# A change to a kernel

A Trainium2 kernel in raw Bass. Each change is traced through the code before it is run; then its result is given, and at the end why.

## The inputs

From the reference program:

~~~python
kernel_name = 'mk_macaron_d1_jaxref_r4_e87e2b'
~~~

The reference program's inputs, by name, type and shape:

~~~text
L0_attn_x: float32 [16, 512, 256]
L0_attn_Wq: float32 [256, 1024]
L0_attn_bq: float32 [1024]
L0_attn_Wkv: float32 [256, 2048]
L0_attn_bkv: float32 [2048]
L0_attn_Wo: float32 [1024, 256]
L0_attn_bo: float32 [256]
L0_ffn_slot_query: float32 [1, 16, 256]
L0_ffn_d_Wq: float32 [256, 256]
L0_ffn_d_Wk: float32 [256, 256]
L0_ffn_d_Wv: float32 [256, 256]
L0_ffn_d_Wo: float32 [256, 256]
L0_ffn_d_bq: float32 [256]
L0_ffn_d_bk: float32 [256]
L0_ffn_d_bv: float32 [256]
L0_ffn_d_bo: float32 [256]
L0_ffn_c_Wq: float32 [256, 256]
L0_ffn_c_Wk: float32 [256, 256]
L0_ffn_c_Wv: float32 [256, 256]
L0_ffn_c_Wo: float32 [256, 256]
L0_ffn_c_bq: float32 [256]
L0_ffn_c_bk: float32 [256]
L0_ffn_c_bv: float32 [256]
L0_ffn_c_bo: float32 [256]
L0_ffn_e_ln_g: float32 [16, 256]
L0_ffn_e_ln_b: float32 [16, 256]
L0_ffn_e_W1: float32 [16, 256, 1024]
L0_ffn_e_b1: float32 [16, 1024]
L0_ffn_e_Wg: float32 [16, 256, 1024]
L0_ffn_e_bg: float32 [16, 1024]
L0_ffn_e_W2: float32 [16, 1024, 256]
L0_ffn_e_b2: float32 [16, 256]
~~~

## The kernel

This version passes the check below. Parts that the changes do not touch are left out, as marked.

~~~python
from contextlib import ExitStack
import numpy as np
import concourse.bass as bass
from concourse import mybir
F32 = mybir.dt.float32
F32R = mybir.dt.float32r
BF16 = mybir.dt.bfloat16
ALU = mybir.AluOpType
ACT = mybir.ActivationFunctionType
AX = mybir.AxisListType
P = 128
B, S, D = 16, 512, 256
TT = S // P
DC = D // P
FH, FDH = 16, 16
NS = 16
HS = FH * NS
HPC = P // FDH
NE, F = 16, 1024
FK = F // P
AH, ADH = 16, 64
AW = AH * ADH
PAIRS = AH // 2
QUAD = 32
# ... lines 25 to 27 left out
    def __init__(self, sem, per, credit=0):
        self.sem, self.per, self.credit = sem, per, credit
    def at(self, j, n):
        assert n + self.credit >= 1 or not isinstance(j, int) or j * self.per + n + self.credit >= 1
        return j * self.per + (n + self.credit)
# ... lines 33 to 35 left out
def bcast(ap, axis, n):
    shape = list(ap.shape)
    return ap.unsqueeze(axis).broadcast_to(shape[:axis] + [n] + shape[axis:])
# ... lines 39 to 44 left out
        sb = lambda n, sh: s.enter_context(nc.sbuf_tensor(n, sh, F32))
        wq, wkT = sb("su_wq", [P, DC, D]), sb("su_wkT", [P, DC, D])
        sqT, bq, bk = sb("su_sqT", [P, DC, NS]), sb("su_bq", [P, DC]), sb("su_bk", [P, DC])
# ... lines 48 to 117 left out
    body(0, first=True)
# ... lines 119 to 123 left out
    for w, src, bias, bsrc, at in ((ring.w1, io["e_W1"], ring.b1, io["e_b1"], w_in[0]), (ring.wg, io["e_Wg"], ring.bg, io["e_bg"], w_in[1])):
# ... lines 125 to 128 left out
def dispatch_phase(nc, io, g, sem, f, x_dram, at_all, ring, w_in):
# ... lines 130 to 133 left out
    NB = 4
# ... lines 135 to 137 left out
    score_mm, max_s, bias_s, exp_s, recip_s, p_s = (
        c("score_mm", DC, DC), c("max", DC), c("bias", DC), c("exp", DC, DC), c("recip", 1), c("p", DC))
    pt_mm, pt_s, at_mm, at_s = c("pt_mm", 2, 4), c("pt", 2, 2), c("at_mm", 1, NB), c("at", 1, 2)
    with ExitStack() as s:
        sb = lambda nm, sh: s.enter_context(nc.sbuf_tensor(name(nm), sh, F32))
        pb = lambda nm, sh: s.enter_context(nc.psum_tensor(name(nm), sh, F32))
        xin, xn = sb("b_x", [P, 2, TT, D]), sb("b_xn", [P, NB, TT, D])
# ... lines 145 to 147 left out
        nmax, ebias, sums, rinv = (sb(x, [P, DC]) for x in ("b_nmax", "b_ebias", "b_sums", "b_rinv"))
        prob, probT = sb("b_prob", [P, 2, DC, S]), sb("b_probT", [P, TT, HS])
        ps_xt, ps_s = pb("ps_xt", [P, DC, S]), pb("ps_s", [P, DC, S])
        ps_pt, ps_at = pb("ps_pt", [P, TT, HS]), pb("ps_at", [P, 2, DC, HS])
# ... lines 152 to 227 left out
            def transpose_x(v):
                pe.wait_ge(xn_s.sem, xn_s.at(v.u, TT))
                pe.wait_ge(xt_s.sem, xt_s.at(v.u, 0))
                for c in range(DC):
                    for i in range(TT):
                        last = nc.tensor.transpose(ps_xt[:, c, i * P:(i + 1) * P],
                                                   xn[:, v.i, i, c * P:(c + 1) * P], g.ident[:])
                    last.then_inc(xt_mm.sem, 1)
            def scores(v):
                pe.wait_ge(xt_s.sem, xt_s.at(v.u, DC))
                pe.wait_ge(exp_s.sem, exp_s.at(v.u, 0))
                for m in range(DC):
                    for c in range(DC):
                        last = nc.tensor.matmul(ps_s[:, m, :], g.G[:, c, m * P:(m + 1) * P], xnT[:, c, :],
                                                start=(c == 0), stop=(c == DC - 1))
                    last.then_inc(score_mm.sem, 1)
# ... lines 244 to 283 left out
            def exps(v, m):
                act.wait_ge(pt_mm.sem, pt_mm.at(v.u, -2))
                act.wait_ge(bias_s.sem, bias_s.at(v.u, m + 1))
                nc.scalar.activation(prob[:, v.par, m, :], ps_s[:, m, :], ACT.Exp, bias=ebias[:, m:m + 1],
                                     accum_out=sums[:, m:m + 1]).then_inc(exp_s.sem, 1)
# ... lines 289 to 308 left out
    one = lambda x: sem(n(x))
    c = lambda x, per: Count(sem(n(x)), per)
    NP = NE // 2
    R = 2 * QUAD
    tab_in, padded, rows_s, v_mm, v_s, o_mm, o_s = (one(x) for x in ("tab", "pad", "rows", "v_mm", "v", "o_mm", "o"))
# ... lines 314 to 316 left out
    ugT_mm, ugT_s, y_mm, y_s, yT_mm, on_s = c("ugT_mm", 1), c("ugT", 1), c("y_mm", 1), c("y", 1), c("yT_mm", 1), c("on", 1)
    kv_mm, kv_s, bk_s = one("kv_mm"), one("kv"), one("bk")
    with ExitStack() as s:
        sb = lambda nm, sh: s.enter_context(nc.sbuf_tensor(name(nm), sh, F32))
        pb = lambda nm, sh: s.enter_context(nc.psum_tensor(name(nm), sh, F32))
        sq, bo = sb("t_sq", [P, 2, D]), sb("t_bo", [P, D])
        gT, bT, b2T = (sb(x, [P, DC, NE]) for x in ("t_gT", "t_bT", "t_b2T"))
        cwk, cwv = sb("t_cwk", [P, DC, D]), sb("t_cwv", [P, DC, D])
        bk, bv, bk4 = sb("t_bk", [P, DC]), sb("t_bv", [P, DC]), sb("t_bk4", [P, DC])
# ... lines 326 to 330 left out
        oT, onT = sb("t_oT", [P, DC, NE, B]), sb("t_onT", [P, DC, NE, B])
# ... lines 332 to 542 left out
def combine_phase(nc, io, g, sem, f, x_dram, out_dram, kT, vT):
# ... lines 544 to 546 left out
    W, NB = 2, 4
    NK = 2 * B // NB
    tab_in, half_s = sem(n("tab")), sem(n("half"))
# ... lines 550 to 553 left out
    xt_mm, xt_s, s_mm, s1_s, o_mm, pt_s = (c(x, 1, 1) for x in ("xt_mm", "xt", "s_mm", "s1", "o_mm", "pt"))
    nm_s, nmr_s = c("nm", 1), c("nmr", 1)
    max_s, sub_s, exp_s, sum_s, rec_s, p_s, xb_s = (c(x, 1) for x in ("max", "sub", "exp", "sum", "rec", "p", "xb"))
    pt_mm, o_s = c("pt_mm", 1, 2), c("o", 1, NB)
# ... lines 558 to 561 left out
    with ExitStack() as s:
        sb = lambda nm, sh: s.enter_context(nc.sbuf_tensor(name(nm), sh, F32))
        pb = lambda nm, sh: s.enter_context(nc.psum_tensor(name(nm), sh, F32))
        bq, bo, boh = sb("t_bq", [P, DC, P]), sb("t_bo", [P, W, D]), sb("t_boh", [P, W, D])
        xin, xb, xo = sb("b_x", [P, NB, W, D]), sb("b_xb", [P, NB, W, D]), sb("b_xo", [P, 2, W, D])
# ... lines 567 to 571 left out
        s1, prob = sb("b_s1", [P, W, HS]), sb("b_prob", [P, 2, W, HS])
# ... lines 573 to 575 left out
        ps_s, ps_pt, ps_o = pb("ps_s", [P, W, HS]), pb("ps_pt", [P, DC, W * P]), pb("ps_o", [P, 2, W, D])
# ... lines 577 to 579 left out
        def _(sp):
# ... lines 581 to 608 left out
        def _(dve):
# ... lines 610 to 633 left out
            def result(v):
                dve.wait_ge(o_mm.sem, o_mm.at(v.u, 1))
                dve.wait_ge(xb_s.sem, xb_s.at(v.u, 1))
                dve.wait_ge(out_s[v.p].sem, out_s[v.p].at(v.j, 0))
                nc.vector.scalar_tensor_tensor(xo[:, v.p], ps_o[:, v.p], 0.5, xb[:, v.i], ALU.mult, ALU.add)\
                    .then_inc(o_s.sem, 1)
# ... lines 640 to 655 left out
        def _(pool):
            pool.wait_ge(half_s, 1)
            def blocks(v):
# ... lines 659 to 681 left out
        def _(pe):
# ... lines 683 to 705 left out
            def transpose_x(v):
                pe.wait_ge(xn_s.sem, xn_s.at(v.u, W))
                pe.wait_ge(xt_s.sem, xt_s.at(v.u, 0))
                for ch in range(DC):
                    for i in range(W):
                        last = nc.tensor.transpose(ps_xt[:, ch, i * P:(i + 1) * P], xn[:, i, ch * P:(ch + 1) * P], g.ident[:])
                last.then_inc(xt_mm.sem, 1)
            def scores(v):
                pe.wait_ge(xt_s.sem, xt_s.at(v.u, 1))
                pe.wait_ge(g_s.sem, g_s.at(v.j, 1))
                pe.wait_ge(s1_s.sem, s1_s.at(v.u, 0))
                for i in range(W):
                    for ch in range(DC):
                        last = nc.tensor.matmul(ps_s[:, i, :], xnT[:, ch, i * P:(i + 1) * P], G[:, v.jp, ch, :],
                                                start=(ch == 0), stop=(ch == DC - 1))
                last.then_inc(s_mm.sem, 1)
# ... lines 722 to 762 left out
        def _(act):
# ... lines 764 to 774 left out
            def values(v):
                act.wait_ge(gu_mm.sem, gu_mm.at(v.j, 2))
                nc.scalar.copy(U[:, v.jp], ps_u[:]).then_inc(g_s.sem, 1)
# ... lines 778 to 784 left out
            def exps(v):
                act.wait_ge(sub_s.sem, sub_s.at(v.u, 1))
                act.wait_ge(pt_mm.sem, pt_mm.at(v.u, -1))
                nc.scalar.activation(prob[:, v.p], s1[:], ACT.Exp).then_inc(exp_s.sem, 1)
            def copy_p(v):
                act.wait_ge(pt_mm.sem, pt_mm.at(v.u, 1))
                act.wait_ge(o_mm.sem, o_mm.at(v.u, 0))
                nc.scalar.copy(pT[:], ps_pt[:]).then_inc(pt_s.sem, 1)
            def body(k, first=False, last=False):
                for i in range(NB):
# ... lines 795 to 803 left out
                    else:
# ... lines 805 to 809 left out
                        exps(unit(k, i))
# ... lines 811 to 818 left out
def attention_phase(nc, io, g, sem, x_dram, out_dram, ffn_sems):
    NP = PAIRS
    WIDTH = [S - kb * P for kb in range(TT)]
    OFF = {}
    TURNS = (None, ((0, 1), (0, 3)), ((0, 2), (1, 2)), ((1, 1), (1, 3)), ((0, 0),), ((1, 0),))
    at = 0
    for turn in TURNS[1:]:
        for hk in turn:
# ... lines 827 to 845 stand in the diff
    PLACE = [slice(o, o + (qt + 1) * P) for qt, o in enumerate((0, 128, 384, 768))]
    def need(eng, cnt, j, value):
        if isinstance(j, int) and j * cnt.per + value + cnt.credit <= 0:
            return
        eng.wait_ge(cnt.sem, cnt.at(j, value))
    def need_held(eng, cnt, j, value):
        if isinstance(j, int) and j * cnt.per + value + cnt.credit <= 0:
            return
        hold(g, eng, cnt.sem, cnt.at(j, value))
    class Slot:
        def __init__(self, j, p, first, last):
            self.j, self.p, self.first, self.last = j, p, first, last
# ... lines 858 to 865 stand in the diff
                slot(Slot(j, p, False, False))
            for p in range(LEAD):
                slot(Slot(j + 1, p, False, False))
        for p in range(LEAD, NP + LEAD):
            slot(Slot(B - 1, p, False, True))
    with ExitStack() as s:
        sb = lambda nm, sh, dt=F32: s.enter_context(nc.sbuf_tensor(n(nm), sh, dt))
        pb = lambda nm, sh: s.enter_context(nc.psum_tensor(n(nm), sh, F32))
        w_parts = {w: [sb(f"w{w}_{x}", [P, 2048], F32R) for x in ("hi", "lo")] for w in ("q", "k", "v", "o")}
# ... lines 875 to 897 stand in the diff
        block = s.enter_context(nc.Block())
        def products(ps, lhs, rhs):
            terms = [(a, b, ch) for a, b in ((0, 0), (0, 1), (1, 0)) for ch in range(len(lhs[0]))]
            for i, (a, b, ch) in enumerate(terms):
                last = nc.tensor.matmul(ps, lhs[a][ch], rhs[b][ch], start=(i == 0), stop=(i == len(terms) - 1))
            return last
        @block.sync
        def _(sp):
            tiles = lambda dram, j: dram[j].rearrange("(i p) d -> p i d", p=P)
            sp.dma_start(xin[:], tiles(x_dram, 0)).then_inc(x_in.sem, 16)
            def weights(i, w):
                sp.dma_start(w_stage[i].rearrange("p (c n) -> p c n", c=PAIRS if w == "o" else DC),
                             io["a_W" + w].rearrange("(c p) n -> p c n", p=P)).then_inc(w_in[i], 16)
# ... lines 911 to 941 stand in the diff
                if p == NP + OUT0 - 1:
                    need_held(sp, xo_s, j, NP)
                    sp.dma_start(tiles(out_dram, j), xout[:]).then_inc(out_s.sem, 16)
            program(sp, slot)
            sp.wait_ge(out_s.sem, out_s.at(B - 1, 16))
# ... lines 947 to 962 stand in the diff
                nc.gpsimd.tensor_tensor(xres[:, i, :], xres[:, i, :], bo[:], ALU.add).then_inc(xb_s.sem, 1)
# ... lines 964 to 978 stand in the diff
            dve.sem_inc(xo_s.sem, 1)
            def weight_low(i):
                dve.wait_ge(w_hi, i + 1)
                hi, lo = w_parts["qkvo"[i]]
                nc.vector.tensor_tensor(lo[:], w_stage[i], hi[:].bitcast(F32), ALU.subtract).then_inc(w_lo, 1)
            def moments(j):
                dve.wait_ge(x_in.sem, x_in.at(j, 16))
                layernorm_stats(nc, g, dve, xin, stats, mv, TT, stats_s, mom_s, j)
            def normalise(j):
                dve.wait_ge(rstd_s.sem, rstd_s.at(j, 1))
                for i in range(TT):
                    nc.vector.tensor_scalar(xin[:, i, :], xin[:, i, :], mv[:, i, 0:1], rstd[:, i:i + 1],
                                            ALU.subtract, ALU.mult).then_inc(xn_s.sem, 1)
# ... lines 992 to 1006 stand in the diff
                dve.wait_ge(wo_mm.sem, wo_mm.at(j, w + 1))
                if grp % 4 == 0:
                    dve.wait_ge(xb_s.sem, xb_s.at(j, TT * (w // NP + 1)))
# ... lines 1010 to 1044 stand in the diff
                nc.vector.tensor_tensor(oT[1][:, at[0], at[1], :], on[:], oT[0][:, at[0], at[1], :].bitcast(F32), ALU.subtract)\
# ... lines 1046 to 1083 stand in the diff
            normalise(0)
            dve.wait_ge(tab_in, 16 * 7)
            nc.vector.tensor_scalar(bqs[:], bq[:], ADH ** -0.5, None, ALU.mult).then_inc(bqs_s, 1)
# ... lines 1087 to 1092 stand in the diff
            act.sem_inc(out_s.sem, 16)
            def weight_high(i):
                act.wait_ge(w_in[i], 16)
                nc.scalar.copy(w_parts["qkvo"[i]][0][:], w_stage[i]).then_inc(w_hi, 1)
# ... lines 1097 to 1168 stand in the diff
            for i in range(2, 4):
                weight_high(i)
            act.wait_ge(bqs_s, 1)
            program(act, slot)
        @block.tensor
# ... lines 1174 to 1303 stand in the diff
    def __init__(self, sb):
        self.w1, self.wg = sb("w1", [P, 2, 2, DC, F]), sb("wg", [P, 2, 2, DC, F])
        self.w2 = sb("w2", [P, 2, 2, FK, D])
# ... lines 1307 to 1309 left out
def macaron_block(nc, io):
    sems = ExitStack()
    with sems, ExitStack() as s:
# ... lines 1313 to 1317 left out
        sb = lambda nm, sh: s.enter_context(nc.sbuf_tensor("sh_" + nm, sh, F32))
        g = Shared()
        g.ident, g.blkmask = sb("ident", [P, P]), sb("blkmask", [P, P])
        g.mhalf = sb("mhalf", [P, TT])
        g.G, g.cb = sb("G", [P, DC, HS]), sb("cb", [P, DC])
        g.wv_pad, g.bv_pad = sb("wv_pad", [P, DC, FH, QUAD]), sb("bv_pad", [P, 4])
        g.wo_pad = sb("wo_pad", [P, 4, D])
# ... lines 1325 to 1329 left out
        with nc.Block() as block:
            @block.gpsimd
            def _(pool):
# ... lines 1333 to 1335 left out
        def ffn(f, src, dst):
            with ExitStack() as t:
                kT = t.enter_context(nc.sbuf_tensor(f"ffn{f}_kT", [P, DC, NS, B], F32))
                vT = t.enter_context(nc.sbuf_tensor(f"ffn{f}_vT", [P, DC, NS, B], F32))
                with ExitStack() as u:
                    at_all = u.enter_context(nc.sbuf_tensor(f"ffn{f}_at", [P, DC, HS, B], F32))
                    ring = ExpertRing(lambda n, sh: u.enter_context(nc.sbuf_tensor(f"ffn{f}_{n}", sh, F32)))
                    w_in = [[sem(f"ex_{w}_in{i}") for i in range(2)] for w in ("w1", "wg", "w2")]
# ... lines 1344 to 1350 left out
def _rotary_order():
    half = ADH // 2
    return np.concatenate([np.arange(0, 16), half + np.arange(0, 16), np.arange(16, 32), half + np.arange(16, 32)])
def _rotary_tables():
    inv = (np.float32(1.0) / np.float32(10000.0) ** (np.arange(0, ADH, 2, dtype=np.float32) / np.float32(ADH))).astype(np.float32)
# ... lines 1356 to 1358 left out
    cos, sin = np.cos(ang)[:, freq].T, np.sin(ang)[:, freq].T * sign[:, None]
    return (np.ascontiguousarray(np.tile(t, (2, 1)).astype(np.float32)) for t in (cos, sin))
def kernel(**inputs):
# ... lines 1362 to 1365 left out
    cols = lambda v: np.ascontiguousarray(v.reshape(-1, P).T)
    rows = lambda v: np.ascontiguousarray(np.broadcast_to(v, (P,) + v.shape))
    byexp = lambda v: np.ascontiguousarray(v.reshape(NE, DC, P).transpose(2, 1, 0))
    pairs = lambda v: np.ascontiguousarray(np.broadcast_to(v[:, None, :], (NE, QUAD, F)).reshape(NE // 2, 2 * QUAD, F))
    order = _rotary_order()
    perm = lambda v: np.ascontiguousarray(v.reshape(-1, AH, ADH)[:, :, order].reshape(v.shape))
    cos, sin = _rotary_tables()
    bv_pad = np.zeros((4, 4, QUAD), np.float32)
    bv_pad[:, :, :FDH] = a["d_bv"].reshape(4, 4, FDH)
    wk, wv = a["a_Wkv"][:, :AW], a["a_Wkv"][:, AW:]
# ... lines 1376 to 1395 left out
    io = {k: nc.dram_tensor("in_" + k, v.shape, mybir.dt.from_np(v.dtype), kind="ExternalInput").ap() for k, v in arrays.items()}
# ... lines 1397 to 1400 left out
~~~

## The check

Each version is built for the chip and then run in the instruction-level simulator with its race detector on. The run must end, and the outputs must be finite and agree with the reference within bounds. A version can fail by a data race, a semaphore race, a deadlock, NaN or inf, wrong values, a read of memory that it has not written, or a refusal by the build. The simulator fills memory that was never written with NaN and refuses most reads of bytes that still belong to an earlier tile.

## Change 1, to the kernel above

~~~diff
--- before.py
+++ after.py
@@ -827,19 +827,20 @@
             OFF[hk] = at
             at += WIDTH[hk[1]]
     FULL = sum(WIDTH)
-    X_LOAD, X_STATS, X_TURN, XRES, OUT0, LEAD = 4, 5, 6, 1, 4, 4
+    X_LOAD, X_TURN, XRES, OUT0, LEAD = 4, 5, 1, 4, 4
+    UNITS = (((3, 0),), ((2, 0),), ((1, 0), (0, 2 * P)))
     n = lambda x: f"att_{x}"
     c = lambda x, per, credit=0: Count(sem(n(x)), per, credit)
     one = lambda x: sem(n(x))
-    tab_in, w_hi, w_lo, bqs_s = (one(x) for x in ("tab", "w_hi", "w_lo", "bqs"))
+    tab_in, w_hi, w_lo, bqs_s, bo_mm, bo_s = (one(x) for x in ("tab", "w_hi", "w_lo", "bqs", "bo_mm", "bo"))
     w_in = [one(f"w{w}_in") for w in "qkvo"]
     x_in, xres_in, out_s = c("x_in", 16), c("xres_in", 16), c("out", 16, 16)
     stats_s, mom_s, veps_s, rstd_s, xn_s = c("stats", TT), c("moments", TT), c("veps", 1), c("rstd", 1), c("xn", TT)
     xt_mm, xhi_s, xlo_s = c("xt_mm", DC), c("xhi", DC), c("xlo", DC)
-    z_mm, z_s, swap_s, sin_s, sum_s, hi_s, lo_s = (
-        [c(f"{x}_{w}", per * NP) for w in "qk"]
-        for x, per in (("z_mm", 1), ("z", 1), ("swap", 128), ("sin", 1), ("sum", 1), ("hi", 1), ("lo", 1)))
-    s_mm, mask_s, max_s, exp_s, rec_s = c("s_mm", 4 * NP), c("mask", 4 * NP), c("max", 4 * NP), c("exp", 8 * NP), c("rec", NP)
+    z_mm, z_s, sin_s, sum_s, hi_s, lo_s = ([c(f"{x}_{w}", NP) for w in "qk"] for x in ("z_mm", "z", "sin", "sum", "hi", "lo"))
+    swap_s = [c(f"swap{i}", 64 * NP) for i in range(2)]
+    s_mm, mask_s, max_s, exp_s = c("s_mm", 3 * NP), c("mask", 3 * NP), c("max", 4 * NP), c("exp", 8 * NP)
+    inv_s, rec_s = c("inv", NP), c("rec", NP)
     pt_mm, pta_s, ptv_s, pv_mm = c("pt_mm", 6 * NP), c("pta", 4 * NP), c("ptv", 2 * NP), c("pv_mm", NP)
     on_s, ohi_s, olo_s = c("on", NP), c("ohi", NP), c("olo", NP)
     v_mm, v_s, wo_mm, xb_s, xo_s = c("v_mm", NP), c("v", NP), c("wo_mm", NP, 1), c("xb", TT), c("xo", NP, 1)
@@ -858,8 +859,16 @@
             self.at = p % NP
         def has(self, q):
             return (q >= 0 or not self.first) and (q < NP or not self.last)
+        def values(self):
+            if self.at == X_TURN:
+                return [u for u in (self.p + 1, self.p + 2) if self.has(u)]
+            if self.at == X_TURN + 1:
+                return []
+            return [self.p + 1] if self.has(self.p + 1) else []
+        def output(self):
+            return self.p >= OUT0 or not self.first
     def program(eng, slot):
-        for p in range(-1, LEAD):
+        for p in range(-2, LEAD):
             slot(Slot(0, p, True, False))
         with eng.Fori(0, B - 1) as j:
             for p in range(LEAD, NP):
@@ -875,23 +884,28 @@
         split = lambda w: [t[:].rearrange("p (c n) -> p c n", c=(PAIRS if w == "o" else DC)) for t in w_parts[w]]
         wq, wk, wv, wo = (split(w) for w in ("q", "k", "v", "o"))
         cos, sin = sb("cos", [P, S]), sb("sin", [P, S])
-        bq, bqs, bk = sb("bq", [P, PAIRS]), sb("bqs", [P, PAIRS]), sb("bk", [P, PAIRS])
-        bv, bo = sb("bv", [P, AW]), sb("bo", [P, D])
+        bq, bqs, bk, bvc = (sb(x, [P, PAIRS]) for x in ("bq", "bqs", "bk", "bvc"))
+        bo = sb("bo", [P, D])
         masked = sb("masked", [P, P], BF16)
         xin, xres, acc, xout = (sb(x, [P, TT, D]) for x in ("x", "xres", "acc", "xout"))
         stats, mv, veps, rstd = sb("st", [P, TT, 6]), sb("mv", [P, TT, 2]), sb("ve", [P, TT]), sb("rs", [P, TT])
         xT = [sb(f"xT_{x}", [P, DC, S], F32R) for x in ("hi", "lo")]
         v = sb("v_sb", [P, 2, TT, 2 * P])
-        z, zs = sb("z_sb", [P, 2, S]), sb("zs", [P, 2, S])
+        z, zs = sb("z_sb", [P, 2, 2, S]), sb("zs", [P, 2, 2, S])
         qk = [[sb(f"{w}T_{x}", [P, 2, S], F32R) for x in ("hi", "lo")] for w in "qk"]
         prob = sb("prob", [P, 2, 2, FULL])
-        nmax, sums, rinv = sb("nmax", [P, 2, TT, 2]), sb("sums", [P, 2, TT, 2]), sb("rinv", [P, TT, 2, ADH])
+        nmax, sums = sb("nmax", [P, 2, TT, 2]), sb("sums", [P, 2, TT, 2])
+        rsum, rinv = sb("rsum", [P, TT, 2]), sb("rinv", [P, TT, 2, ADH])
         probT = sb("probT", [P, 2 * FULL])
         R, on = sb("R", [P, 2, S]), sb("on", [P, S])
         oT = [sb(f"oT_{x}", [P, 2, 2, S], F32R) for x in ("hi", "lo")]
         ps_s = [pb(f"ps_s{i}", [P, 2, S]) for i in range(2)]
         ps_z = [pb(f"ps_z{i}", [P, S]) for i in range(2)]
-        ps_pt, ps_pv = pb("ps_pt", [P, S]), pb("ps_pv", [P, S])
+        ps_p = [pb(f"ps_p{i}", [P, S]) for i in range(2)]
+        turn_bank = lambda p, k: ps_p[(p + k) % 2]
+        mix_bank = lambda p: ps_p[p % 2]
+        v_bank = lambda u: ps_z[1 if u % NP == X_TURN + 2 else 0]
+        out_bank = lambda w: ps_z[0 if (w + OUT0) % NP == X_TURN else 1]
         flat = prob[:].rearrange("p a h n -> p (a h n)")
         w_stage = [flat[:, 0:2048], flat[:, 2048:4096], v[:].rearrange("p a t n -> p (a t n)"), probT[:, 0:2048]]
         of_head = lambda hh: slice(hh * ADH, (hh + 1) * ADH)
@@ -911,31 +925,29 @@
             for i, w in enumerate("qk"):
                 weights(i, w)
             for dst, src in ((bq[:], io["a_bq"]), (bk[:], io["a_bk"]), (cos[:], io["cos"]), (sin[:], io["sin"]),
-                             (masked[:], io["masked"]), (bv[:], io["a_bv"]), (bo[:], io["a_bo"])):
+                             (masked[:], io["masked"]), (bo[:], io["a_bo"])):
                 sp.dma_start(dst, src).then_inc(tab_in, 16)
+            sp.dma_start(bvc[:], io["a_bv"][0].rearrange("(q p) -> p q", p=P), allow_slow_non_contiguous=True).then_inc(tab_in, 16)
             for i, w in enumerate("vo"):
                 weights(2 + i, w)
             for h in ffn_sems:
                 sp.sem_clear(h)
-            def swap(j, p, i):
-                need_held(sp, z_s[i], j, p + 1)
+            def swap(j, u):
+                for part in z_s:
+                    need_held(sp, part, j, u + 1)
                 for at in range(0, P, 32):
                     for a, b in ((at, at + 16), (at + 16, at)):
-                        sp.dma_start(zs[a:a + 16, i, :], z[b:b + 16, i, :]).then_inc(swap_s[i].sem, 16)
+                        sp.dma_start(zs[a:a + 16, u % 2], z[b:b + 16, u % 2]).then_inc(swap_s[u % 2].sem, 16)
             def slot(t):
                 j, p = t.j, t.p
-                if t.at == NP - 1 and t.has(p + 1):
-                    swap(j, p + 1, 0)
-                if t.has(p + 1):
-                    swap(j, p + 1, 1)
-                if t.at != X_TURN and t.has(p + 2):
-                    swap(j, p + 2, 0)
                 if p == XRES:
                     need_held(sp, xo_s, j, 2 - NP)
                     sp.dma_start(xres[:], tiles(x_dram, j)).then_inc(xres_in.sem, 16)
                 if p == X_LOAD and not t.last:
                     need_held(sp, xt_mm, j, DC)
                     sp.dma_start(xin[:], tiles(x_dram, j + 1)).then_inc(x_in.sem, 16)
+                if t.has(p + 2):
+                    swap(j, p + 2)
                 if p == OUT0 - 1 and not t.first:
                     need_held(sp, xo_s, j, 0)
                     sp.dma_start(tiles(out_dram, j - 1), xout[:]).then_inc(out_s.sem, 16)
@@ -947,16 +959,18 @@
         @block.gpsimd
         def _(pool):
             pool.wait_ge(tab_in, 16 * 7)
-            def rotate(j, p, i):
-                pool.wait_ge(swap_s[i].sem, swap_s[i].at(j, 128 * (p + 1)))
-                nc.gpsimd.tensor_tensor(z[:, i, :], z[:, i, :], cos[:], ALU.mult)
-                nc.gpsimd.tensor_tensor(zs[:, i, :], zs[:, i, :], sin[:], ALU.mult).then_inc(sin_s[i].sem, 1)
-                pool.wait_ge(sin_s[i].sem, sin_s[i].at(j, p + 1))
-                nc.gpsimd.tensor_tensor(z[:, i, :], z[:, i, :], zs[:, i, :], ALU.add).then_inc(sum_s[i].sem, 1)
-            def key_low(j, p):
-                pool.wait_ge(hi_s[1].sem, hi_s[1].at(j, p + 1))
+            def rotate(j, u, i):
+                m = u % 2
+                if i == 1:
+                    pool.wait_ge(swap_s[m].sem, swap_s[m].at(j, 128 * (u // 2 + 1)))
+                nc.gpsimd.tensor_tensor(z[:, m, i, :], z[:, m, i, :], cos[:], ALU.mult)
+                nc.gpsimd.tensor_tensor(zs[:, m, i, :], zs[:, m, i, :], sin[:], ALU.mult).then_inc(sin_s[i].sem, 1)
+                pool.wait_ge(sin_s[i].sem, sin_s[i].at(j, u + 1))
+                nc.gpsimd.tensor_tensor(z[:, m, i, :], z[:, m, i, :], zs[:, m, i, :], ALU.add).then_inc(sum_s[i].sem, 1)
+            def key_low(j, u):
+                pool.wait_ge(hi_s[1].sem, hi_s[1].at(j, u + 1))
                 hi, lo = qk[1]
-                nc.gpsimd.tensor_tensor(lo[:, p % 2, :], z[:, 1, :], hi[:, p % 2, :].bitcast(F32), ALU.subtract)\
+                nc.gpsimd.tensor_tensor(lo[:, u % 2, :], z[:, u % 2, 1, :], hi[:, u % 2, :].bitcast(F32), ALU.subtract)\
                     .then_inc(lo_s[1].sem, 1)
             def residual(j, i):
                 pool.wait_ge(xres_in.sem, xres_in.at(j, 16))
@@ -964,15 +978,16 @@
             def slot(t):
                 j, p = t.j, t.p
                 if t.has(p + 1):
+                    rotate(j, p + 1, 1)
                     rotate(j, p + 1, 0)
-                    rotate(j, p + 1, 1)
                     key_low(j, p + 1)
                 if p in (XRES + 1, XRES + 2):
                     for i in range(2):
                         residual(j, 2 * (p - XRES - 1) + i)
-                if p == X_STATS and not t.last:
+                if p == X_LOAD and not t.last:
                     layernorm_rstd(nc, g, pool, mv, veps, rstd, TT, mom_s, veps_s, rstd_s, j + 1)
             layernorm_rstd(nc, g, pool, mv, veps, rstd, TT, mom_s, veps_s, rstd_s, 0)
+            pool.wait_ge(bo_s, 1)
             program(pool, slot)
         @block.vector
         def _(dve):
@@ -992,15 +1007,8 @@
             def x_low(j):
                 for ch in range(DC):
                     dve.wait_ge(xhi_s.sem, xhi_s.at(j, ch + 1))
-                    nc.vector.tensor_tensor(xT[1][:, ch, :], ps_z[ch][:], xT[0][:, ch, :].bitcast(F32), ALU.subtract)\
+                    nc.vector.tensor_tensor(xT[1][:, ch, :], ps_z[1 - ch][:], xT[0][:, ch, :].bitcast(F32), ALU.subtract)\
                         .then_inc(xlo_s.sem, 1)
-            def values(j, u):
-                ch, half = u // 2, u % 2
-                need(dve, pv_mm, j, 2 * (ch - 2) + 2)
-                dve.wait_ge(v_mm.sem, v_mm.at(j, u + 1))
-                cols = slice((ch % 4) * 2 * P, (ch % 4 + 1) * 2 * P)
-                nc.vector.tensor_tensor(v[:, ch % 2, 2 * half:2 * half + 2, :], ps_z[1][:].rearrange("p (t n) -> p t n", t=2),
-                                        bcast(bv[:, cols], 1, 2), ALU.add).then_inc(v_s.sem, 1)
             def result(j, w):
                 grp, half = w // 2, w % 2
                 t = slice(2 * half, 2 * half + 2)
@@ -1010,35 +1018,37 @@
                 if grp % 4 == 3:
                     dve.wait_ge(out_s.sem, out_s.at(j, 16 * (w // NP)))
                 dst, src = (xout if grp % 4 == 3 else acc), (xres if grp % 4 == 0 else acc)
-                nc.vector.tensor_tensor(dst[:, t, :], ps_z[1][:].rearrange("p (t d) -> p t d", t=2), src[:, t, :], ALU.add)\
+                nc.vector.tensor_tensor(dst[:, t, :], out_bank(w)[:].rearrange("p (t d) -> p t d", t=2), src[:, t, :], ALU.add)\
                     .then_inc(xo_s.sem, 1)
-            def query_low(j, p):
-                dve.wait_ge(hi_s[0].sem, hi_s[0].at(j, p + 1))
+            def query_low(j, u):
+                dve.wait_ge(hi_s[0].sem, hi_s[0].at(j, u + 1))
                 hi, lo = qk[0]
-                nc.vector.tensor_tensor(lo[:, p % 2, :], z[:, 0, :], hi[:, p % 2, :].bitcast(F32), ALU.subtract)\
+                nc.vector.tensor_tensor(lo[:, u % 2, :], z[:, u % 2, 0, :], hi[:, u % 2, :].bitcast(F32), ALU.subtract)\
                     .then_inc(lo_s[0].sem, 1)
             def largest(j, p, i):
-                qt, ps = TT - 1 - i, ps_s[i % 2]
-                diagonal = ps[:, :, qt * P:(qt + 1) * P]
-                dve.wait_ge(s_mm.sem, s_mm.at(j, 4 * p + i + 1))
-                nc.vector.tensor_tensor(diagonal, diagonal, bcast(masked[:], 1, 2), ALU.add).then_inc(mask_s.sem, 1)
-                dve.wait_ge(mask_s.sem, mask_s.at(j, 4 * p + i + 1))
-                nc.vector.tensor_reduce(nmax[:, p % 2, qt, :], ps[:, :, 0:(qt + 1) * P], AX.X, ALU.max, negate=True)\
-                    .then_inc(max_s.sem, 1)
+                ps, tiles = ps_s[(3 * p + i) % 2], UNITS[i]
+                (qt, at), blocks = tiles[0], len(tiles)
+                diagonal = ps[:, :, at + qt * P:at + (qt + blocks) * P].rearrange("p h (b k) -> p h b k", k=P)
+                dve.wait_ge(s_mm.sem, s_mm.at(j, 3 * p + i + 1))
+                nc.vector.tensor_tensor(diagonal, diagonal, bcast(bcast(masked[:], 1, blocks), 1, 2), ALU.add).then_inc(mask_s.sem, 1)
+                dve.wait_ge(mask_s.sem, mask_s.at(j, 3 * p + i + 1))
+                for qt, at in tiles:
+                    nc.vector.tensor_reduce(nmax[:, p % 2, qt, :], ps[:, :, at:at + (qt + 1) * P], AX.X, ALU.max, negate=True)\
+                        .then_inc(max_s.sem, 1)
             def reciprocals(j, p):
                 dve.wait_ge(exp_s.sem, exp_s.at(j, 8 * p + 8))
-                need(dve, pt_mm, j, 6 * (p - 1) + 1)
-                nc.vector.reciprocal(rinv[:], bcast(sums[:, p % 2], 3, ADH)).then_inc(rec_s.sem, 1)
+                need(dve, rec_s, j, p)
+                nc.vector.reciprocal(rsum[:], sums[:, p % 2]).then_inc(inv_s.sem, 1)
             def copy_pt(j, p, k):
                 need(dve, pv_mm, j, p)
                 dve.wait_ge(pt_mm.sem, pt_mm.at(j, 6 * p + k + 1))
                 a = OFF[TURNS[k][0]]
-                nc.vector.tensor_copy(probT[:, a:a + S], ps_pt[:]).then_inc(ptv_s.sem, 1)
+                nc.vector.tensor_copy(probT[:, a:a + S], turn_bank(p, k)[:]).then_inc(ptv_s.sem, 1)
             def divide(j, p):
                 dve.wait_ge(pv_mm.sem, pv_mm.at(j, p + 1))
                 dve.wait_ge(pta_s.sem, pta_s.at(j, 4 * p + 1))
                 need(dve, ohi_s, j, p)
-                nc.vector.tensor_tensor(on[:], ps_pv[:], R[:, p % 2, :], ALU.mult).then_inc(on_s.sem, 1)
+                nc.vector.tensor_tensor(on[:], mix_bank(p)[:], R[:, p % 2, :], ALU.mult).then_inc(on_s.sem, 1)
             def low_part(j, p):
                 dve.wait_ge(ohi_s.sem, ohi_s.at(j, p + 1))
                 at = (p // 2) % 2, p % 2
@@ -1046,38 +1056,31 @@
                     .then_inc(olo_s.sem, 1)
             def slot(t):
                 j, p = t.j, t.p
+                if t.has(p):
+                    largest(j, p, 0)
                 if t.has(p - 1):
                     reciprocals(j, p - 1)
                 if t.has(p):
-                    largest(j, p, 0)
+                    largest(j, p, 1)
+                if t.has(p - 2):
+                    divide(j, p - 2)
+                if p == X_TURN + 1 and not t.last:
+                    x_low(j + 1)
                 if p == X_TURN and not t.last:
                     normalise(j + 1)
-                if t.has(p - 2):
-                    divide(j, p - 2)
-                if t.has(p):
-                    largest(j, p, 1)
-                if t.at != NP - 1 and t.has(p + 1):
-                    query_low(j, p + 1)
                 if t.has(p - 2):
                     low_part(j, p - 2)
                 if t.has(p - 1):
                     copy_pt(j, p - 1, 1)
+                    copy_pt(j, p - 1, 3)
                 if t.has(p):
                     largest(j, p, 2)
-                if t.at == NP - 1 and t.has(p + 1):
+                if t.has(p + 1):
                     query_low(j, p + 1)
-                if t.has(p + 1):
-                    values(j, p + 1)
-                if p == X_STATS and not t.last:
+                if t.output():
+                    result(j, p - OUT0)
+                if p == X_LOAD and not t.last:
                     moments(j + 1)
-                if t.has(p - 1):
-                    copy_pt(j, p - 1, 3)
-                if p >= OUT0 or not t.first:
-                    result(j, p - OUT0)
-                if t.has(p):
-                    largest(j, p, 3)
-                if p == X_TURN and not t.last:
-                    x_low(j + 1)
             moments(0)
             for i in range(2):
                 weight_low(i)
@@ -1087,6 +1090,8 @@
             x_low(0)
             for i in range(2, 4):
                 weight_low(i)
+            dve.wait_ge(bo_mm, 1)
+            nc.vector.tensor_tensor(bo[:], ps_p[0][:, 0:D], bo[:], ALU.add).then_inc(bo_s, 1)
             program(dve, slot)
         @block.scalar
         def _(act):
@@ -1097,72 +1102,83 @@
             def x_high(j):
                 for ch in range(DC):
                     act.wait_ge(xt_mm.sem, xt_mm.at(j, ch + 1))
-                    nc.scalar.copy(xT[0][:, ch, :], ps_z[ch][:]).then_inc(xhi_s.sem, 1)
-            def evacuate(j, p, i):
-                act.wait_ge(z_mm[i].sem, z_mm[i].at(j, p + 1))
-                need(act, lo_s[i], j, p)
-                at = p % NP
-                nc.scalar.activation(z[:, i, :], ps_z[0][:], ACT.Identity, bias=(bqs, bk)[i][:, at:at + 1],
+                    nc.scalar.copy(xT[0][:, ch, :], ps_z[1 - ch][:]).then_inc(xhi_s.sem, 1)
+            def evacuate(j, u, i):
+                act.wait_ge(z_mm[i].sem, z_mm[i].at(j, u + 1))
+                need(act, lo_s[i], j, u - 1)
+                at = u % NP
+                nc.scalar.activation(z[:, u % 2, i, :], ps_z[i][:], ACT.Identity, bias=(bqs, bk)[i][:, at:at + 1],
                                      scale=(ADH ** -0.5, 1.0)[i]).then_inc(z_s[i].sem, 1)
-            def high(j, p, i):
-                act.wait_ge(sum_s[i].sem, sum_s[i].at(j, p + 1))
-                need(act, s_mm, j, 4 * (p - 1))
-                nc.scalar.copy(qk[i][0][:, p % 2, :], z[:, i, :]).then_inc(hi_s[i].sem, 1)
-            def exps(j, p, i):
-                qt = TT - 1 - i
+            def high(j, u, i):
+                act.wait_ge(sum_s[i].sem, sum_s[i].at(j, u + 1))
+                need(act, s_mm, j, 3 * (u - 1))
+                nc.scalar.copy(qk[i][0][:, u % 2, :], z[:, u % 2, i, :]).then_inc(hi_s[i].sem, 1)
+            def exps(j, p, qt):
+                i = min(TT - 1 - qt, 2)
+                ps, at = ps_s[(3 * p + i) % 2], dict(UNITS[i])[qt]
                 need(act, pt_mm, j, 6 * (p - 1))
-                act.wait_ge(max_s.sem, max_s.at(j, 4 * p + i + 1))
+                act.wait_ge(max_s.sem, max_s.at(j, 4 * p + (1, 2, 4)[i]))
                 for hh in range(2):
-                    nc.scalar.activation(prob[:, p % 2, hh, PLACE[qt]], ps_s[i % 2][:, hh, 0:(qt + 1) * P], ACT.Exp,
+                    nc.scalar.activation(prob[:, p % 2, hh, PLACE[qt]], ps[:, hh, at:at + (qt + 1) * P], ACT.Exp,
                                          bias=nmax[:, p % 2, qt, hh:hh + 1],
                                          accum_out=sums[:, p % 2, qt, hh:hh + 1]).then_inc(exp_s.sem, 1)
+            def spread(j, p):
+                act.wait_ge(inv_s.sem, inv_s.at(j, p + 1))
+                need(act, pt_mm, j, 6 * (p - 1) + 1)
+                nc.scalar.copy(rinv[:], bcast(rsum[:], 3, ADH)).then_inc(rec_s.sem, 1)
+            def values(j, u):
+                ck, half = u // 2, u % 2
+                act.wait_ge(v_mm.sem, v_mm.at(j, u + 1))
+                need(act, pv_mm, j, 2 * (ck - 2) + 2)
+                nc.scalar.copy(v[:, ck % 2, 2 * half:2 * half + 2, :], v_bank(u)[:].rearrange("p (t n) -> p t n", t=2))\
+                    .then_inc(v_s.sem, 1)
             def copy_r(j, p):
                 need(act, on_s, j, p - 1)
                 act.wait_ge(pt_mm.sem, pt_mm.at(j, 6 * p + 1))
-                nc.scalar.copy(R[:, p % 2, :], ps_pt[:]).then_inc(pta_s.sem, 1)
+                nc.scalar.copy(R[:, p % 2, :], turn_bank(p, 0)[:]).then_inc(pta_s.sem, 1)
             def copy_pt(j, p, k):
                 need(act, pv_mm, j, p)
                 act.wait_ge(pt_mm.sem, pt_mm.at(j, 6 * p + k + 1))
                 a = OFF[TURNS[k][0]]
-                nc.scalar.copy(probT[:, a:a + S], ps_pt[:]).then_inc(pta_s.sem, 1)
+                nc.scalar.copy(probT[:, a:a + S], turn_bank(p, k)[:]).then_inc(pta_s.sem, 1)
             def high_part(j, p):
                 act.wait_ge(on_s.sem, on_s.at(j, p + 1))
                 need(act, wo_mm, j, 2 * (p // 2) - 2)
                 nc.scalar.copy(oT[0][:, (p // 2) % 2, p % 2, :], on[:]).then_inc(ohi_s.sem, 1)
             def slot(t):
                 j, p = t.j, t.p
-                if t.at == NP - 1 and t.has(p + 1):
-                    evacuate(j, p + 1, 0)
-                if t.has(p + 1):
-                    evacuate(j, p + 1, 1)
+                if p == X_TURN + 1 and not t.last:
+                    x_high(j + 1)
                 if t.has(p):
-                    exps(j, p, 0)
-                if t.at != NP - 1 and t.has(p + 1):
-                    high(j, p + 1, 0)
+                    exps(j, p, 3)
+                if t.has(p - 1):
+                    spread(j, p - 1)
+                if t.has(p):
+                    exps(j, p, 2)
                 if t.has(p - 2):
                     high_part(j, p - 2)
+                if t.has(p + 2):
+                    evacuate(j, p + 2, 0)
                 if t.has(p - 1):
                     copy_r(j, p - 1)
-                if t.has(p):
-                    exps(j, p, 1)
-                if t.at == NP - 1 and t.has(p + 1):
-                    high(j, p + 1, 0)
-                if t.at != X_TURN and t.has(p + 2):
-                    evacuate(j, p + 2, 0)
-                if t.has(p):
-                    exps(j, p, 2)
-                if t.has(p - 1):
-                    copy_pt(j, p - 1, 2)
+                if t.has(p + 2):
+                    evacuate(j, p + 2, 1)
                 if t.has(p + 1):
                     high(j, p + 1, 1)
                 if t.has(p - 1):
+                    copy_pt(j, p - 1, 2)
+                for u in t.values():
+                    values(j, u)
+                if t.has(p + 1):
+                    high(j, p + 1, 0)
+                if t.has(p):
+                    exps(j, p, 1)
+                if t.has(p - 1):
                     copy_pt(j, p - 1, 4)
                 if t.has(p):
-                    exps(j, p, 3)
+                    exps(j, p, 0)
                 if t.has(p - 1):
                     copy_pt(j, p - 1, 5)
-                if p == X_TURN and not t.last:
-                    x_high(j + 1)
             for i in range(2):
                 weight_high(i)
             x_high(0)
@@ -1174,130 +1190,148 @@
         def _(pe):
             pe.sem_inc(wo_mm.sem, 1)
             pe.wait_ge(tab_in, 16 * 7)
-            def transpose_x(j):
+            def transpose_x(j, first=False):
                 pe.wait_ge(xn_s.sem, xn_s.at(j, TT))
-                need(pe, z_s[1], j, 0)
-                need(pe, xo_s, j, X_TURN - OUT0 + 1 - NP)
                 for ch in range(DC):
+                    if not first:
+                        cnt, value = ((v_s, 0), (xo_s, X_TURN - OUT0 + 1 - NP))[ch]
+                        pe.wait_ge(cnt.sem, cnt.at(j, value))
                     for i in range(TT):
-                        last = nc.tensor.transpose(ps_z[ch][:, i * P:(i + 1) * P], xin[:, i, ch * P:(ch + 1) * P], g.ident[:])
+                        last = nc.tensor.transpose(ps_z[1 - ch][:, i * P:(i + 1) * P], xin[:, i, ch * P:(ch + 1) * P], g.ident[:])
                     last.then_inc(xt_mm.sem, 1)
-            def project(j, p, i):
-                at = p % NP
-                if i == 1:
-                    need(pe, z_s[0], j, p + 1)
-                elif at == 0:
-                    pe.wait_ge(xlo_s.sem, xlo_s.at(j, DC * (p // NP + 1)))
+            def output_bias():
+                pe.wait_ge(w_in[3], 16)
+                raw = w_stage[3].rearrange("p (c n) -> p c n", c=PAIRS)
+                for q in range(PAIRS):
+                    last = nc.tensor.matmul(ps_p[0][:, 0:D], bvc[:, q:q + 1].broadcast_to([P, P]), raw[:, q, :],
+                                            start=(q == 0), stop=(q == PAIRS - 1))
+                last.then_inc(bo_mm, 1)
+            def project(t, u, i):
+                j, at = t.j, u % NP
+                if at == 0:
+                    pe.wait_ge(xlo_s.sem, xlo_s.at(j, DC * (u // NP + 1)))
+                elif i == 0:
+                    if at == 1:
+                        need(pe, z_s[0], j, u)
+                    else:
+                        need(pe, v_s, j, u - 1)
                 else:
-                    need(pe, z_s[1], j, p)
+                    need(pe, xo_s, j, u - 2 - OUT0)
+                    if t.first:
+                        need(pe, z_s[1], j, u)
                 w = (wq, wk)[i]
-                products(ps_z[0][:], [[part[:, ch, at * P:(at + 1) * P] for ch in range(DC)] for part in w],
+                products(ps_z[i][:], [[part[:, ch, at * P:(at + 1) * P] for ch in range(DC)] for part in w],
                          [[part[:, ch, :] for ch in range(DC)] for part in xT]).then_inc(z_mm[i].sem, 1)
-            def values(j, u):
-                ck, half = u // 2, u % 2
-                if u % NP == 0:
-                    pe.wait_ge(xlo_s.sem, xlo_s.at(j, DC * (u // NP + 1)))
-                else:
-                    need(pe, xo_s, j, u - 1 - OUT0)
+            def values(t, u, half):
+                ck, side, second = u // 2, u % 2, v_bank(u) is ps_z[1]
+                if half == 0:
+                    part = z_s[1 if second else 0]
+                    pe.wait_ge(part.sem, part.at(t.j, u + (1 if second else 2) if t.has(u + 1) else u + 1))
                 cols = slice((ck % 4) * 2 * P, (ck % 4 + 1) * 2 * P)
-                for k in range(2):
-                    at = slice((2 * half + k) * P, (2 * half + k + 1) * P)
-                    out = products(ps_z[1][:, k * 2 * P:(k + 1) * 2 * P], [[part[:, ch, at] for ch in range(DC)] for part in xT],
-                                   [[part[:, ch, cols] for ch in range(DC)] for part in wv])
-                out.then_inc(v_mm.sem, 1)
+                at = slice((2 * side + half) * P, (2 * side + half + 1) * P)
+                out = products(v_bank(u)[:, half * 2 * P:(half + 1) * 2 * P], [[part[:, ch, at] for ch in range(DC)] for part in xT],
+                               [[part[:, ch, cols] for ch in range(DC)] for part in wv])
+                if half == 1:
+                    out.then_inc(v_mm.sem, 1)
             def scores(j, p, i):
-                qt, ps = TT - 1 - i, ps_s[i % 2]
+                ps = ps_s[(3 * p + i) % 2]
                 if i == 0:
                     for part in lo_s:
                         pe.wait_ge(part.sem, part.at(j, p + 1))
-                need(pe, exp_s, j, 8 * p + 2 * i - 2)
-                wide = max((qt + 1) * P, 2 * P)
+                need(pe, exp_s, j, 8 * p + (-4, 0, 2)[i])
                 q, k = qk
-                for m, (a, b) in enumerate(((0, 0), (0, 1), (1, 0))):
-                    for hh in range(2):
-                        last = nc.tensor.matmul(ps[:, hh, 0:wide], q[a][of_head(hh), p % 2, qt * P:(qt + 1) * P],
-                                                k[b][of_head(hh), p % 2, 0:wide], start=(m == 0), stop=(m == 2))
+                for qt, at in UNITS[i]:
+                    wide = max((qt + 1) * P, 2 * P)
+                    for m, (a, b) in enumerate(((0, 0), (0, 1), (1, 0))):
+                        for hh in range(2):
+                            last = nc.tensor.matmul(ps[:, hh, at:at + wide], q[a][of_head(hh), p % 2, qt * P:(qt + 1) * P],
+                                                    k[b][of_head(hh), p % 2, 0:wide], start=(m == 0), stop=(m == 2))
                 last.then_inc(s_mm.sem, 1)
             def spread_sums(j, p):
                 pe.wait_ge(rec_s.sem, rec_s.at(j, p + 1))
-                need(pe, pta_s, j, 4 * p)
                 for qt in range(TT):
-                    last = nc.tensor.transpose(ps_pt[:, qt * P:(qt + 1) * P], rinv[:, qt].rearrange("p h e -> p (h e)"), g.ident[:])
+                    last = nc.tensor.transpose(turn_bank(p, 0)[:, qt * P:(qt + 1) * P], rinv[:, qt].rearrange("p h e -> p (h e)"), g.ident[:])
                 last.then_inc(pt_mm.sem, 1)
             def transposes(j, p, k):
                 if k == 1:
-                    pe.wait_ge(exp_s.sem, exp_s.at(j, 8 * p + 8))
-                if k in (2, 4):
-                    pe.wait_ge(ptv_s.sem, ptv_s.at(j, 2 * p + k // 2))
+                    need(pe, on_s, j, p)
+                elif k in (2, 4):
+                    pe.wait_ge(pta_s.sem, pta_s.at(j, 4 * p + k // 2))
                 else:
-                    pe.wait_ge(pta_s.sem, pta_s.at(j, 4 * p + (k + 1) // 2))
+                    pe.wait_ge(ptv_s.sem, ptv_s.at(j, 2 * p + (k - 1) // 2))
                 at = 0
                 for hh, kb in TURNS[k]:
                     for qt in range(kb, TT):
-                        last = nc.tensor.transpose(ps_pt[:, at:at + P], prob[:, p % 2, hh, PLACE[qt]][:, kb * P:(kb + 1) * P], g.ident[:])
+                        last = nc.tensor.transpose(turn_bank(p, k)[:, at:at + P], prob[:, p % 2, hh, PLACE[qt]][:, kb * P:(kb + 1) * P], g.ident[:])
                         at += P
                 last.then_inc(pt_mm.sem, 1)
             def mix(j, p):
                 pe.wait_ge(pta_s.sem, pta_s.at(j, 4 * p + 4))
                 pe.wait_ge(ptv_s.sem, ptv_s.at(j, 2 * p + 2))
                 pe.wait_ge(v_s.sem, v_s.at(j, 2 * (p // 2) + 2))
-                need(pe, on_s, j, p)
                 for kb in range(TT):
                     for hh in range(2):
                         col = (p % 2) * P + hh * ADH
-                        last = nc.tensor.matmul(ps_pv[of_head(hh), kb * P:S], v[:, (p // 2) % 2, kb, col:col + ADH],
+                        last = nc.tensor.matmul(mix_bank(p)[of_head(hh), kb * P:S], v[:, (p // 2) % 2, kb, col:col + ADH],
                                                 probT[:, OFF[hh, kb]:OFF[hh, kb] + WIDTH[kb]], start=(kb == 0), stop=(kb == TT - 1))
                 last.then_inc(pv_mm.sem, 1)
-            def output(j, w, values_before):
+            def output(t, w, k):
                 grp, half = w // 2, w % 2
-                pe.wait_ge(olo_s.sem, olo_s.at(j, 2 * grp + 2))
-                if values_before:
-                    pe.wait_ge(v_s.sem, v_s.at(j, w + OUT0 + 2))
-                else:
-                    pe.wait_ge(xo_s.sem, xo_s.at(j, w))
-                for k in range(2):
-                    at = slice((2 * half + k) * P, (2 * half + k + 1) * P)
-                    pairs = [(2 * grp + m) % NP for m in range(2)]
-                    out = products(ps_z[1][:, k * D:(k + 1) * D], [[part[:, grp % 2, m, at] for m in range(2)] for part in oT],
-                                   [[part[:, q, :] for q in pairs] for part in wo])
-                out.then_inc(wo_mm.sem, 1)
+                if k == 0:
+                    pe.wait_ge(olo_s.sem, olo_s.at(t.j, 2 * grp + 2))
+                    if t.at == X_TURN or t.last and t.p == X_TURN + 1:
+                        pe.wait_ge(v_s.sem, v_s.at(t.j, t.p + 2))
+                    elif t.last and t.p > X_TURN + 1:
+                        pe.wait_ge(xo_s.sem, xo_s.at(t.j, w))
+                    else:
+                        pe.wait_ge(z_s[1].sem, z_s[1].at(t.j, t.p + 3))
+                at = slice((2 * half + k) * P, (2 * half + k + 1) * P)
+                pairs = [(2 * grp + m) % NP for m in range(2)]
+                out = products(out_bank(w)[:, k * D:(k + 1) * D], [[part[:, grp % 2, m, at] for m in range(2)] for part in oT],
+                               [[part[:, q, :] for q in pairs] for part in wo])
+                if k == 1:
+                    out.then_inc(wo_mm.sem, 1)
             def slot(t):
                 j, p = t.j, t.p
+                first_value, turned, out = t.values()[0:1], t.has(p - 1), t.output()
                 if t.has(p):
                     scores(j, p, 0)
-                if t.at == NP - 1 and t.has(p + 1):
-                    project(j, p + 1, 0)
-                if t.has(p + 1):
-                    project(j, p + 1, 1)
+                    scores(j, p, 1)
                 if t.has(p - 2):
                     mix(j, p - 2)
-                if t.has(p):
-                    scores(j, p, 1)
-                if t.has(p - 1):
+                if t.has(p + 2):
+                    project(t, p + 2, 0)
+                if turned:
                     spread_sums(j, p - 1)
-                if t.at != X_TURN and t.has(p + 2):
-                    project(j, p + 2, 0)
-                if t.has(p - 1):
+                if t.has(p + 2):
+                    project(t, p + 2, 1)
+                if turned:
                     transposes(j, p - 1, 1)
+                for u in first_value:
+                    values(t, u, 0)
+                if turned:
+                    transposes(j, p - 1, 2)
+                for u in first_value:
+                    values(t, u, 1)
+                if turned:
+                    transposes(j, p - 1, 3)
+                for u in t.values()[1:]:
+                    for half in range(2):
+                        values(t, u, half)
                 if t.has(p):
                     scores(j, p, 2)
-                if t.has(p + 1):
-                    values(j, p + 1)
-                if t.has(p - 1):
-                    transposes(j, p - 1, 2)
-                if p >= OUT0 or not t.first:
-                    output(j, p - OUT0, t.has(p + 1))
-                if t.has(p - 1):
-                    transposes(j, p - 1, 3)
-                if t.has(p):
-                    scores(j, p, 3)
-                if t.has(p - 1):
+                if out:
+                    output(t, p - OUT0, 0)
+                if turned:
                     transposes(j, p - 1, 4)
+                if out:
+                    output(t, p - OUT0, 1)
+                if turned:
+                    transposes(j, p - 1, 5)
                 if p == X_TURN and not t.last:
                     transpose_x(j + 1)
-                if t.has(p - 1):
-                    transposes(j, p - 1, 5)
-            transpose_x(0)
+            transpose_x(0, first=True)
+            output_bias()
             pe.wait_ge(w_lo, 4)
             program(pe, slot)
 class ExpertRing:
~~~

### Trace

1. The hunks, in order.
- Constants and semaphores: X_STATS goes, X_TURN=5, UNITS added. `swap_s` is now by parity at 64*NP=512 per batch. s_mm and mask are 3 per pair; inv, bo_mm and bo_s are new.
- Slot: `values()` and `output()` added; program starts at p=-2.
- SBUF/PSUM: z and zs become [P,2,2,S]; bv is replaced by bvc; rsum is new; ps_pt/ps_pv become ps_p[0..1], chosen by turn_bank and mix_bank; v_bank and out_bank choose between ps_z banks.
- SP: bvc load, joint q/k swap, new order.
- GpSimd: parity rotate, key first, wait on bo_s.
- DVE: values removed, three score units, small reciprocal, new order, bo update.
- ACT: values and spread added, new order.
- PE: output_bias, new bank waits, new order.

2. Space. Attention tensors in bytes per partition: weights 65536, cos/sin 4096, small biases 128, bo 1024, masked 256, four x buffers 16384, statistics 160, xT 8192, v 8192, z/zs 16384, qk 16384, prob 20480, nmax/sums/rsum 160, rinv 2048, probT 10240, R/on 6144, oT 16384. The sum is 192192. Printed shared tensors add about 11304, giving 203496 against about 212992. PSUM uses 4+2+2=8 banks. Some shared lines are left out, but over 9 KB remain.

3. Score units. Unit 2 holds qt=1 at columns 0:256 and qt=0 at 256:512. Does `start` for qt=0 spoil qt=1? The Trainium skill's PSUM page says the flag clears bits and not data, and the qt=1 group is already closed. The diagonal slice is 128:384: the first block is qt=1's diagonal, the second is qt=0's at 256. The mask broadcasts to [P,2,2,128]. Maxima run 1,2,4 and `(1, 2, 4)[i]` matches.
Bank reuse at (3p+i)%2: unit 0 follows unit 1 of p-1, whose exps end at 8p-4. Unit 1 follows unit 2, ending at 8p. Unit 2 follows unit 0, ending at 8p+2. These equal `(-4, 0, 2)[i]`. 3*8 is even, so parity survives a batch.

4. Swap semaphore. Could DMAs of u and u+2 share `swap_s[m]` in flight? swap(u+2) needs z_s at u+3; evacuate(u+2) has `need(act, lo_s[i], j, u - 1)`, there lo_s>=u+1, so both low parts of u exist. Each follows rotate(u), which waited for all 128. The same chain protects z and zs. Counts: u=0 gives 128, u=6 gives 512, u=8 gives 640; four swaps per parity per batch make 512. Rotate i=0 has no swap wait, but i=1 precedes it on the same queue with a wait for the joint transfer. Closed.

5. ps_p. In slot p, mix(p-2) uses bank p%2 and spread_sums(p-1) the other. transposes k=1 returns to mix's bank after `need(pe, on_s, j, p)`, the divide of p-2. k=2 waits pta 4p'+1, k=3 ptv 2p'+1, k=4 pta 4p'+2, k=5 ptv 2p'+2: each is the copy of that bank's previous turn. The next mix waits pta 4p'+4 and covers k=4; spread_sums after it relies on that same wait for k=5. Prob's dropped exp wait is covered: rec follows inv, which follows `exp_s.at(j, 8 * p + 8)`.

6. ps_z[0]. project(u,0) at slot u-2 follows values(u-2), so v_s>=u-1. At slot 7 the previous slot has no values, and `at == 1` waits z_s[0]>=u. At slot 6 xlo>=4 above j*2 covers both ch banks. The first value waits z_s[0]>=u+2, the evacuation of u+1. Slot 5's output uses bank 0 after v_s>=7, values(6). transpose_x ch 1 then waits xo at(j+1,-6), result w=1.

7. ps_z[1]. project(u,1) waits xo for w=u-7, the output of the slot before. In the first loop trip (j=0, p=4) no output preceded, t.first is false, and xo at(0,0)=1 is met by the initial increment. Does project(6,1) overwrite an unevacuated K(5)? project(6,0) has just waited v_s>=5, values(4), which ACT issues in slot 3 after evacuate(5,1). The PSUM page calls the ScalarE queue strict FIFO, so K(5) has been read. Closed.
values(7) waits z_s[1]>=8; transpose_x ch 0 waits v_s at(j+1,0), all eight values; ordinary outputs wait z_s[1]>=p+3. In the last part, p=6 waits v_s>=8 and p=7..11 wait the prior result. With w at most 7, bank 0 is chosen only at p=5.

8. values() trips: p=-2 (at 6) none, p=-1 gives 0, p=0..4 give 1..5, p=5 gives 6 and 7, p=6 none, p=7 gives the next batch's 0. In the last part `has(8)` is false. Eight v_mm and v_s per batch. xT is rewritten only after transpose_x, which follows values(7) on PE. The v overwrite waits pv_mm 2*(ck-2)+2; for u=7 it is 4, reached by mix(3) at the top of slot 5.

9. Output bias. bvc gives lhsT[k,m]=bv[q*128+k] for every m, so the eight matmuls produce bv@Wo on all partitions. Softmax rows sum to one, so moving bv past the mix is exact in algebra. Pair q's columns match Wo's `(c p)` rows. Who writes the raw weight? w_in[3] is waited. tab_in still counts six loads plus bvc, 7*16. DVE adds into bo after bo_mm; GpSimd waits bo_s before residual. The first reuse of ps_p[0], spread_sums(0), follows rec, inv and thus the bo add on DVE. probT's first copies follow pt_mm, after output_bias on PE. Whether the builder takes the step-0 stationary operand is not printed; F32 with a 128-column view violates no stated rule.

10. Reciprocals. rsum rewrite waits `rec_s` at p, spread(p-1). rinv rewrite waits pt_mm 6(p-1)+1. sums is reused after pt_mm 6(p-1), which includes spread_sums(p-2). Closed.

11. Deadlock, slot p. PE scores 0 releases largest 0, exps(3) and reciprocals; spread then releases spread_sums. scores 1 releases largest 1 and exps(2); mix releases divide, high_part, low_part. Both evacuations release the values; transposes 1 and 3 release DVE copies, then largest 2. transposes 2 and values precede high(.,0), exps(1), copy 4. GpSimd key_low needs high(.,1), whose key rotation comes first.
Slot 5: normalise needs rstd from slot 4, whose moments follow SP's x load placed before swap(6). Slot 6: x_high opens ACT; DVE x_low follows divide(4), whose mix precedes the waiting project(8,0). No cycle. At start-up, bo_mm needs only transpose_x(0) and DMA.

12. No fault was found. The riskiest access is the K projection into ps_z[1] at the first loop trip, closed by `need(pe, v_s, j, u - 1)` together with ACT's order. What remains is unseen shared space and builder handling of the bvc operand and DMA. The forecast is a pass.

Verdict before the run: it passes the check (chance of passing: 82 in 100).

### Result

The version passed the check. It also gave the right result on a Trainium2 chip.

## Why change 1 passed

A near version failed with a data race:

~~~text
PsumBankConflict: PSUM bank conflict (core 0): Activation READ(att_ps_s0) and the earlier DVE READ(att_ps_s0) both use PSUM bank 0, partitions 0-31, and nothing orders them: the earlier instruction is DVE instruction #766 and engine Activation is only synchronized with DVE instructions through #765.
Prior Instruction I-4494 : DVE TensorReduce out=[dt.float32@att_nmax_set:[[16, 128], [1, 2]]] in=[dt.float32@att_ps_s0_set+256:[[1024, 128], [512, 2], [1, 128]]] op=AluOpType.max axis=AxisListType.X negate=True  update:S[att_max]++1
[cut]
~~~

From that version to this one:

~~~diff
--- before.py
+++ after.py
@@ -1118,5 +1118,5 @@
                 ps, at = ps_s[(3 * p + i) % 2], dict(UNITS[i])[qt]
                 need(act, pt_mm, j, 6 * (p - 1))
-                act.wait_ge(max_s.sem, max_s.at(j, 4 * p + TT - qt))
+                act.wait_ge(max_s.sem, max_s.at(j, 4 * p + (1, 2, 4)[i]))
                 for hh in range(2):
                     nc.scalar.activation(prob[:, p % 2, hh, PLACE[qt]], ps[:, hh, at:at + (qt + 1) * P], ACT.Exp,
~~~

The delicate place is score unit 2. `UNITS[2]` puts query tile 1 at columns 0:256 and tile 0 at 256:512 of the same bank of each head. `largest(j, p, 2)` reads that bank with two `tensor_reduce` instructions, raising `max_s` to 4p+3 and then 4p+4. `exps(j, p, 1)` reads only tile 1, so a value-only dependency would end at 4p+3. At that count the DVE may still be reading tile 0 in the same bank.

The PSUM page states the deciding rule: ScalarE and VectorE must not access one bank and quadrant together, reads against reads included, even at disjoint columns. `max_s.at(j, 4 * p + (1, 2, 4)[i])` makes both unit-2 exponentials wait for both reduces.

The near version's `4 * p + TT - qt` gives 3 for tile 1. Its message names exactly that: the earlier read is the reduce at `att_ps_s0_set+256`, 128 columns wide, which is tile 0, and Activation was synchronized through #765 but not #766. Likely the ACT reader is `exps(j, p, 1)`, as the cut message omits it. For tiles 3, 2 and 0 the two formulas agree (1, 2, 4). The near version on a chip was not run. The page reports wrong read data and status 1004 for such pairs.

The trace in hindsight. The forecast was right. The relevant step is 3: "Maxima run 1,2,4 and `(1, 2, 4)[i]` matches". The count is right as a total per unit, but the step never says that tile 1's own maximum is ready at 3 and that the wait for 4 keeps the DVE and ACT off one bank. Step 12 named the `ps_z[1]` projection as riskiest instead. The space sum (192192, then 203496), swap counts and exp bounds recount correctly. Step 2 rested partly on left-out shared lines; the pass settles that the space fits, and that the builder takes the broadcast `bvc` operand and its DMA.

To carry over. When a change packs two score tiles into one PSUM bank read by both DVE and ACT, check that the ACT wait covers every DVE access to that bank, not only the reduce whose result it uses.
